# Weight transposes of the bit-linear FFN moved from the tensor engine to DMA transposes, with new layouts for `w1T` and `w2T`

A Trainium2 kernel in raw Bass, reviewed for correctness before it was run.

## The reference

~~~python
import numpy as np
import jax
import jax.numpy as jnp
def _softmax(x, axis=-1):
    return jax.nn.softmax(x, axis=axis)
def _gelu(x):
    return jax.nn.gelu(x, approximate=True)
def _silu(x):
    return jax.nn.silu(x)
def _sigmoid(x):
    return jax.nn.sigmoid(x)
def _layernorm(x, axis=-1, eps=1e-05):
    m = jnp.mean(x, axis=axis, keepdims=True)
    v = jnp.var(x, axis=axis, keepdims=True)
    return (x - m) / jnp.sqrt(v + eps)
def _scatter_add(tgt, idx, src, axis=0):
    return tgt.at[idx].add(src)
def _segment_sum(src, seg, n):
    return jax.ops.segment_sum(src, seg, n)
kernel_name = 'mk_adaln_ffn_d1_seqx_r8_f84b39'
def setup_inputs(seed: int=0):
    np.random.seed(seed)
    _w = jnp.asarray
    def _rec_inputs():
        import jax
        import jax.numpy as jnp
        _rk = jax.random.key(seed)
        x = -8.015e-05 + 0.9999 * jax.random.normal(jax.random.fold_in(_rk, 1), (16, 128, 256), jnp.float32)
        _lenS = 128 - jax.random.randint(jax.random.fold_in(_rk, 7), (16,), 0, max(1, 128 // 4) + 1, jnp.int32)
        _lenS2 = 128 - jax.random.randint(jax.random.fold_in(_rk, 8), (16,), 0, max(1, 128 // 4) + 1, jnp.int32)
        cond_1024 = 0.00191187 + 0.999416 * jax.random.normal(jax.random.fold_in(_rk, 11), (16, 128), jnp.float32)
        return (x, cond_1024)
    x, cond_1024 = _rec_inputs()
    def _L0_cond_setup():
        import jax, jax.numpy as jnp
        import numpy as np
        B, N, V_DIM, Q_DIM = (32, 100, 256, 128)
        key = jax.random.key(seed)
        k1, k2, k3, k4 = jax.random.split(key, 4)
        v = jax.random.normal(k1, (B, N, V_DIM), dtype=jnp.float32)
        q = jax.random.normal(k2, (B, Q_DIM), dtype=jnp.float32)
        W3 = jax.random.normal(k3, (Q_DIM, V_DIM), dtype=jnp.float32) * (1.0 / np.sqrt(Q_DIM))
        b3 = jnp.zeros((V_DIM,), dtype=jnp.float32)
        W2 = jax.random.normal(k4, (V_DIM, V_DIM), dtype=jnp.float32) * (1.0 / np.sqrt(V_DIM))
        b2 = jnp.zeros((V_DIM,), dtype=jnp.float32)
        return {'v': v, 'q': q, 'W3': W3, 'b3': b3, 'W2': W2, 'b2': b2}
    _L0_cond_all = _L0_cond_setup()
    _L0_cond_in = {k: v for k, v in _L0_cond_all.items() if k in ('W3', 'b3', 'W2', 'b2')}
    del _L0_cond_all
    def _L0_ffn_setup():
        import jax, jax.numpy as jnp
        import numpy as np
        EPS = 1e-05
        def _act_quant(x):
            scale = 127.0 / jnp.clip(jnp.max(jnp.abs(x), axis=-1, keepdims=True), EPS)
            return jnp.clip(jnp.round(x * scale), -128.0, 127.0) / scale
        def _weight_quant(w):
            scale = 1.0 / jnp.clip(jnp.mean(jnp.abs(w)), EPS)
            return jnp.clip(jnp.round(w * scale), -1.0, 1.0) / scale
        def _bitlinear(x, w):
            xq = x + jax.lax.stop_gradient(_act_quant(x) - x)
            wq = w + jax.lax.stop_gradient(_weight_quant(w) - w)
            return jnp.einsum('bsd,hd->bsh', xq, wq)
        key = jax.random.key(seed)
        k1, k2, k3 = jax.random.split(key, 3)
        B, S, D, H = (4, 512, 256, 1024)
        x = jax.random.normal(k1, (B, S, D), dtype=jnp.float32)
        w1 = jax.random.normal(k2, (H, D), dtype=jnp.float32) * (1.0 / np.sqrt(D))
        w2 = jax.random.normal(k3, (D, H), dtype=jnp.float32) * (1.0 / np.sqrt(H))
        return {'x': x, 'w1': w1, 'w2': w2}
    _L0_ffn_all = _L0_ffn_setup()
    _L0_ffn_in = {k: v for k, v in _L0_ffn_all.items() if k in ('w1', 'w2')}
    del _L0_ffn_all
    return {'x': x, 'cond_1024': cond_1024, 'L0_cond_W3': _L0_cond_in['W3'], 'L0_cond_b3': _L0_cond_in['b3'], 'L0_cond_W2': _L0_cond_in['W2'], 'L0_cond_b2': _L0_cond_in['b2'], 'L0_ffn_w1': _L0_ffn_in['w1'], 'L0_ffn_w2': _L0_ffn_in['w2']}
def reference(x, cond_1024, L0_cond_W3, L0_cond_b3, L0_cond_W2, L0_cond_b2, L0_ffn_w1, L0_ffn_w2):
    import jax
    import jax.numpy as jnp
    def _L0_cond_ref(v, q, W3, b3, W2, b2):
        import jax, jax.numpy as jnp
        import numpy as np
        B, N, V_DIM, Q_DIM = (32, 100, 256, 128)
        q_emb = jax.nn.relu(q @ W3 + b3)
        n = v.shape[1]
        v_sum = jnp.sum(v, axis=1, keepdims=True)
        x = (n * v + v_sum) * q_emb[:, None, :]
        return jax.nn.relu(x @ W2 + b2)
    def _L0_ffn_ref(x, w1, w2):
        import jax, jax.numpy as jnp
        import numpy as np
        EPS = 1e-05
        def _act_quant(x):
            scale = 127.0 / jnp.clip(jnp.max(jnp.abs(x), axis=-1, keepdims=True), EPS)
            return jnp.clip(jnp.round(x * scale), -128.0, 127.0) / scale
        def _weight_quant(w):
            scale = 1.0 / jnp.clip(jnp.mean(jnp.abs(w)), EPS)
            return jnp.clip(jnp.round(w * scale), -1.0, 1.0) / scale
        def _bitlinear(x, w):
            xq = x + jax.lax.stop_gradient(_act_quant(x) - x)
            wq = w + jax.lax.stop_gradient(_weight_quant(w) - w)
            return jnp.einsum('bsd,hd->bsh', xq, wq)
        h = _bitlinear(x, w1)
        h = jax.nn.gelu(h)
        return _bitlinear(h, w2)
    x = x + _L0_ffn_ref(_L0_cond_ref(x, cond_1024, L0_cond_W3, L0_cond_b3, L0_cond_W2, L0_cond_b2), L0_ffn_w1, L0_ffn_w2)
    return x
_drawn_inputs = setup_inputs
def setup_inputs(seed=0):
    import zlib
    import numpy as np
    out = dict(_drawn_inputs(seed))
    spreads = {'L0_cond_b3': (0.0, 0.1), 'L0_cond_b2': (0.0, 0.1)}
    factors = {}
    for name, (base, spread) in spreads.items():
        noise = np.random.default_rng([zlib.crc32(name.encode()), seed]).standard_normal(out[name].shape)
        drawn = base * np.exp(spread * noise) if base else spread * noise
        out[name] = jnp.asarray(drawn.astype(out[name].dtype))
    for name, factor in factors.items():
        out[name] = (out[name] * factor).astype(out[name].dtype)
    return out
~~~

## The kernel before

This version passed the check below.

~~~python
import concourse.bass as bass
from concourse import mybir
from contextlib import ExitStack
def adaln_bit_ffn_kernel(
    nc: bass.Bass,
    x: bass.AP,
    cond: bass.AP,
    cond_w3: bass.AP,
    cond_b3: bass.AP,
    cond_w2: bass.AP,
    cond_b2: bass.AP,
    ffn_w1: bass.AP,
    ffn_w2: bass.AP,
    out: bass.AP,
):
    fp32 = mybir.dt.float32
    bf16 = mybir.dt.bfloat16
    fp16 = mybir.dt.float16
    ALU = mybir.AluOpType
    ACT = mybir.ActivationFunctionType
    AX = mybir.AxisListType
    B, N, D = x.shape
    Q = cond.shape[1]
    H = ffn_w1.shape[0]
    P = 128
    C = D // P
    K = H // P
    KH = K // 2
    HH = H // 2
    W = H * D
    EPS = 1e-5
    QMAX = 127.0
    Y_BASE = 128.0
    G_BASE = 1536.0
    W_BASE = 1.5 * 2.0 ** 23
    H_BANK = 512
    U = 2
    PAIRS = B // U
    Y_LAG, YT_LAG = 2, 4
    XT_SLOTS = 3
    G_LAG, O_LAG = 3, 4
    G_SLOTS, O_SLOTS = 4, 2
    B_PEEL = 4
    LAST = (B - 1) % G_SLOTS
    W_TOTAL_AT = [4, 6]
    WARM_UP = 8
    X_LOADS = [(0, 2), (2, 4), (4, 6), (6, 8), (8, 12), (12, B)]
    ctx = ExitStack()
    with ctx:
        def sb(name, shape, dt):
            return ctx.enter_context(nc.sbuf_tensor(name, shape, dt))
        def sem(name):
            return ctx.enter_context(nc.semaphore(name))
        x_sb = sb("x_sb", [P, B, D], fp32)
        cond_sb = sb("cond_sb", [B + C, Q], fp32)
        condT = sb("condT", [Q, B + C], fp32)
        cw3 = sb("cw3", [Q, D], fp32)
        cw2 = sb("cw2", [P, C, D], fp32)
        cb2 = sb("cb2", [P, D], fp32)
        w1_f = sb("w1_f", [P, K * D], fp32)
        w2_f = sb("w2_f", [P, C * H], fp32)
        w1_q = sb("w1_q", [P, K, D], bf16)
        w2_q = sb("w2_q", [P, C, H], bf16)
        w1T = sb("w1T", [P, C, H], bf16)
        w2T = sb("w2T", [P, K, D], bf16)
        abs_scratch = sb("abs_scratch", [P, 2, K * D], fp32)
        ident = sb("ident", [P, P], fp32)
        ident_bf = sb("ident_bf", [P, P], bf16)
        ident_h = sb("ident_h", [P, P], fp16)
        ones = sb("ones", [P, P], fp32)
        minus_base = sb("minus_base", [P, 1], fp32)
        q = sb("q", [P, B, C], fp32)
        n_q = sb("n_q", [P, B, C], fp32)
        x_sum = sb("x_sum", [P, 2, U, C], fp32)
        x_sum_q = sb("x_sum_q", [P, 2, U, C], fp32)
        w_rows = sb("w_rows", [P, 2], fp32)
        w_mean = sb("w_mean", [P, 2], fp32)
        w_neg = sb("w_neg", [P, 2], fp32)
        w_inv = sb("w_inv", [P, 2], fp32)
        xxT = sb("xxT", [P, XT_SLOTS, U, C, N], fp32)
        y = sb("y", [P, 2, U, D], fp32)
        y_max = sb("y_max", [P, 2, U], fp32)
        y_step = sb("y_step", [P, B], fp32)
        y_inv = sb("y_inv", [P, 2, U], fp32)
        yq = sb("yq", [P, 2, U, D], bf16)
        yqT = sb("yqT", [P, C, B * N], bf16)
        h_scale = sb("h_scale", [P, B], fp32)
        g = sb("g", [P, G_SLOTS, H], fp32)
        g_max = sb("g_max", [P, G_SLOTS], fp32)
        g_step = sb("g_step", [P, G_SLOTS], fp32)
        g_inv = sb("g_inv", [P, G_SLOTS], fp32)
        o_scale = sb("o_scale", [P, B], fp32)
        gq = sb("gq", [P, G_SLOTS, H], fp16)
        half_max = sb("half_max", [P, 2], fp32)
        gqT = sb("gqT", [P, G_SLOTS, K, N], bf16)
        banks = ctx.enter_context(nc.psum_tensor("banks", [P, 8, H_BANK], fp32))
        xT_ps = [banks[:, s, :].rearrange("p (u c n) -> p u c n", u=U, c=C) for s in (0, 1)]
        y_ps = [banks[:, s, :].rearrange("p (u d) -> p u d", u=U) for s in (2, 3)]
        yqT_ps = [banks[:, s, 0:U * D // 2].bitcast(bf16) for s in (4, 5)]
        w1T_ps = [banks[:, s, :].bitcast(bf16) for s in (6, 7)]
        w2T_ps = [banks[:, s, :].bitcast(bf16) for s in (2, 3)]
        small_ps = banks[:, 7, :]
        h_ps = [banks[:, 6:8, :], banks[:, 0:2, :]]
        gT_ps = [banks[:, s, :].bitcast(fp16) for s in (4, 5)]
        o_ps = [banks[:, s, 0:D] for s in (2, 3)]
        x_in = [sem(f"x_in{n}") for n in range(len(X_LOADS))]
        cond_in, cw3_in, cw2_in, cb2_in = (sem(n) for n in ("cond_in", "cw3_in", "cw2_in", "cb2_in"))
        w1_in, w2_in, stored = sem("w1_in"), sem("w2_in"), sem("stored")
        zeroed, ident_ok, ident16_ok, ones_ok = (sem(n) for n in ("zeroed", "ident_ok", "ident16_ok", "ones_ok"))
        condT_ps_ok, condT_ok, q_ps_ok, q_ok, n_q_ok = (
            sem(n) for n in ("condT_ps_ok", "condT_ok", "q_ps_ok", "q_ok", "n_q_ok"))
        w_rows_ok = [sem("w1_rows_ok"), sem("w2_rows_ok")]
        w_total_ok, w_mean_ok, w_inv_ok, w_clip_ok, w_based_ok = (
            sem(n) for n in ("w_total_ok", "w_mean_ok", "w_inv_ok", "w_clip_ok", "w_based_ok"))
        w_q_ok, wT_ps_ok, wT_act, wT_dve = (sem(n) for n in ("w_q_ok", "wT_ps_ok", "wT_act", "wT_dve"))
        xT_ps_ok, x_sum_ok, x_sum_q_ok, xxT_ok = (sem(n) for n in ("xT_ps_ok", "x_sum_ok", "x_sum_q_ok", "xxT_ok"))
        y_ps_ok, y_ok = sem("y_ps_ok"), sem("y_ok")
        y_step_ok, y_inv_ok, yq_ok, yqT_ps_ok, yqT_ok, h_scale_ok = (
            sem(n) for n in ("y_step_ok", "y_inv_ok", "yq_ok", "yqT_ps_ok", "yqT_ok", "h_scale_ok"))
        h_ok, g_ok, g_max_ok, g_step_ok, g_inv_ok, gq_ok = (
            sem(n) for n in ("h_ok", "g_ok", "g_max_ok", "g_step_ok", "g_inv_ok", "gq_ok"))
        gT_ps_ok, gqT_ok = sem("gT_ps_ok"), sem("gqT_ok")
        h_half_ok, g_half_ok, half_max_ok, gq_half_ok, gT_half_ok, gqT_half_ok = (
            sem(n) for n in ("h_half_ok", "g_half_ok", "half_max_ok", "gq_half_ok", "gT_half_ok", "gqT_half_ok"))
        o_scale_ok, o_ps_ok, o_ok = sem("o_scale_ok"), sem("o_ps_ok"), sem("o_ok")
        waited = sem("waited")
        block = ctx.enter_context(nc.Block())
        def wait_apart(eng, s, value):
            eng.wait_ge(s, value)
            eng.sem_inc(waited, 1)
        def store_one(eng, t):
            eng.wait_ge(o_ok, O_SLOTS + t + 1)
            eng.dma_start(out[t:t + 1].rearrange("b n d -> n b d"), x_sb[:, t:t + 1, :]).then_inc(stored, 16)
        def early(t, n):
            return isinstance(t, int) and t < n
        @block.sync
        def _(sp):
            def load_x(n):
                a, b = X_LOADS[n]
                sp.dma_start(x_sb[:, a:b, :], x[a:b].rearrange("b n d -> n b d")).then_inc(x_in[n], 16)
            load_x(0)
            sp.dma_start(cw3[:, :], cond_w3).then_inc(cw3_in, 16)
            load_x(1)
            load_x(2)
            load_x(3)
            sp.dma_start(w1_f[:, :].rearrange("p (k d) -> p k d", k=K),
                         ffn_w1.rearrange("(k p) d -> p k d", p=P)).then_inc(w1_in, 16)
            load_x(4)
            sp.dma_start(w2_f[:, :].rearrange("p (c h) -> p c h", c=C),
                         ffn_w2.rearrange("(c p) h -> p c h", p=P)).then_inc(w2_in, 16)
            load_x(5)
            with sp.Fori(0, B - B_PEEL - (U - 1), U) as t:
                sp.wait_ge(o_ok, O_SLOTS + t + U)
                sp.dma_start(out[bass.ds(t, U)].rearrange("b n d -> n b d"),
                             x_sb[:, bass.ds(t, U), :]).then_inc(stored, 16)
            for t in range(B - B_PEEL, B, 2):
                store_one(sp, t)
            sp.wait_ge(stored, 16 * ((B - B_PEEL) // U + B_PEEL))
        @block.gpsimd
        def _(pool):
            nc.gpsimd.memset(ident[:, :], 0.0).then_inc(zeroed, 1)
            pool.wait_ge(zeroed, 1)
            nc.gpsimd.affine_select(out=ident[:, :], in_=ident[:, :], compare_op=ALU.not_equal, fill=1.0,
                                    base=0, pattern=[[-1, P]], channel_multiplier=1).then_inc(ident_ok, 1)
            def y_integers(p):
                pool.wait_ge(y_inv_ok, p + 1)
                if p >= 2:
                    pool.wait_ge(yqT_ps_ok, p - 1)
                for u in range(U):
                    last = nc.gpsimd.tensor_scalar(yq[:, p % 2, u, :], y[:, p % 2, u, :], y_inv[:, p % 2, u:u + 1],
                                                   Y_BASE, ALU.mult, ALU.add)
                last.then_inc(yq_ok, 1)
            def w_based(n, w_f):
                pool.wait_ge(w_clip_ok, n + 1)
                nc.gpsimd.tensor_scalar(w_f[:, :], w_f[:, :], w_inv[:, n:n + 1], W_BASE,
                                        ALU.mult, ALU.add).then_inc(w_based_ok, 1)
            def w_integers(n, w_f, w_q):
                pool.wait_ge(w_based_ok, n + 1)
                nc.gpsimd.tensor_scalar(w_q, w_f[:, :], -W_BASE, 1.0, ALU.add, ALU.mult).then_inc(w_q_ok, 1)
            def g_integers(t, s):
                pool.wait_ge(g_inv_ok, t + 1)
                if not early(t, G_SLOTS):
                    wait_apart(pool, gT_ps_ok, t + 1 - G_SLOTS)
                nc.gpsimd.tensor_scalar(gq[:, s, :], g[:, s, :], g_inv[:, s:s + 1], G_BASE,
                                        ALU.mult, ALU.add).then_inc(gq_ok, 1)
            y_integers(0)
            y_integers(1)
            w_based(0, w1_f)
            y_integers(2)
            w_integers(0, w1_f, w1_q[:, :, :].rearrange("p k d -> p (k d)"))
            y_integers(3)
            w_based(1, w2_f)
            y_integers(4)
            w_integers(1, w2_f, w2_q[:, :, :].rearrange("p c h -> p (c h)"))
            y_integers(5)
            y_integers(6)
            g_integers(0, 0)
            y_integers(7)
            for t in range(1, B_PEEL):
                g_integers(t, t)
            with pool.Fori(B_PEEL, B - B_PEEL - 3, G_SLOTS) as i:
                for u in range(G_SLOTS):
                    g_integers(i + u, u)
            for t in range(B - B_PEEL, B - 1):
                g_integers(t, t % G_SLOTS)
            pool.wait_ge(g_inv_ok, B)
            pool.wait_ge(gT_ps_ok, B - G_SLOTS)
            nc.gpsimd.tensor_scalar(gq[:, LAST, HH:H], g[:, LAST, HH:H], g_inv[:, LAST:LAST + 1], G_BASE,
                                    ALU.mult, ALU.add).then_inc(gq_ok, 1)
        @block.scalar
        def _(act):
            act.dma_start(cond_sb[0:B, :], cond).then_inc(cond_in, 16)
            act.dma_start(cond_sb[B:B + C, :], cond_b3.rearrange("(c d) -> c d", c=C)).then_inc(cond_in, 16)
            act.dma_start(cw2[:, :, :], cond_w2.rearrange("(c p) e -> p c e", p=P)).then_inc(cw2_in, 16)
            act.dma_start(cb2[:, :], cond_b2.rearrange("(o e) -> o e", o=1).broadcast_to([P, D])).then_inc(cb2_in, 16)
            nc.scalar.preload_act_table(ACT.Gelu_apprx_tanh)
            def scaled_x(p):
                act.wait_ge(x_sum_q_ok, p + 1)
                if p == 0:
                    act.wait_ge(n_q_ok, 1)
                if p >= XT_SLOTS:
                    act.wait_ge(y_ps_ok, p + 1 - XT_SLOTS)
                for u in range(U):
                    for c in range(C):
                        last = nc.scalar.activation(xxT[:, p % XT_SLOTS, u, c, :], xT_ps[p % 2][:, u, c, :], ACT.Identity,
                                                    scale=n_q[:, U * p + u, c:c + 1], bias=x_sum_q[:, p % 2, u, c:c + 1])
                    last.then_inc(xxT_ok, 1)
            def turned_y(p):
                act.wait_ge(yqT_ps_ok, p + 1)
                nc.scalar.activation(
                    yqT[:, :, U * p * N:U * (p + 1) * N].rearrange("p c (u n) -> p u c n", u=U),
                    yqT_ps[p % 2].rearrange("p (u c n) -> p u c n", u=U, c=C),
                    ACT.Relu, bias=minus_base[:, :]).then_inc(yqT_ok, 1)
            def w_abs(n, w_f, w_in):
                act.wait_ge(w_in, 16)
                nc.scalar.activation(abs_scratch[:, n, :], w_f[:, :], ACT.Abs,
                                     accum_out=w_rows[:, n:n + 1]).then_inc(w_rows_ok[n], 1)
            def w_turned(n, wT_part, wT_ps):
                act.wait_ge(wT_ps_ok, n + 1)
                nc.scalar.copy(wT_part, wT_ps[0]).then_inc(wT_act, 1)
            for j in range(PAIRS):
                if j == 3:
                    w_abs(0, w1_f, w1_in)
                if j == PAIRS - 1:
                    w_turned(0, w1T[:, 0, :], w1T_ps)
                scaled_x(j)
                if j == 4:
                    w_abs(1, w2_f, w2_in)
                if j >= YT_LAG:
                    turned_y(j - YT_LAG)
            def gelu(t, s):
                act.wait_ge(h_ok, t + 1)
                if not early(t, G_SLOTS):
                    act.wait_ge(gq_ok, t + 1 - G_SLOTS)
                nc.scalar.activation(g[:, s, :], h_ps[s % 2].rearrange("p b n -> p (b n)"), ACT.Gelu_apprx_tanh,
                                     scale=h_scale[:, bass.ds(t, 1)]).then_inc(g_ok, 1)
            def turned_g(t, s):
                act.wait_ge(gT_ps_ok, t + 1)
                nc.scalar.activation(gqT[:, s, :, :].rearrange("p k n -> p (k n)"), gT_ps[s % 2], ACT.Copy,
                                     bias=-G_BASE).then_inc(gqT_ok, 1)
            act.wait_ge(h_scale_ok, 1)
            gelu(0, 0)
            turned_y(PAIRS - 4)
            gelu(1, 1)
            turned_y(PAIRS - 3)
            turned_y(PAIRS - 2)
            gelu(2, 2)
            w_turned(1, w2T[:, 0:KH, :].rearrange("p k d -> p (k d)"), w2T_ps)
            turned_y(PAIRS - 1)
            turned_g(0, 0)
            gelu(3, 3)
            act.wait_ge(h_scale_ok, 2)
            with act.Fori(B_PEEL, B - B_PEEL - 3, G_SLOTS) as i:
                for u in range(G_SLOTS):
                    turned_g(i + u - G_LAG, (u - G_LAG) % G_SLOTS)
                    gelu(i + u, u)
            for i in range(B - B_PEEL, B - 1):
                turned_g(i - G_LAG, (i - G_LAG) % G_SLOTS)
                gelu(i, i % G_SLOTS)
            turned_g(B - 1 - G_LAG, (B - 1 - G_LAG) % G_SLOTS)
            act.wait_ge(h_half_ok, 1)
            act.wait_ge(gq_ok, B - G_SLOTS)
            nc.scalar.activation(g[:, LAST, 0:HH], h_ps[LAST % 2][:, 0, :], ACT.Gelu_apprx_tanh,
                                 scale=h_scale[:, B - 1:B]).then_inc(g_half_ok, 1)
            act.wait_ge(h_ok, B)
            nc.scalar.activation(g[:, LAST, HH:H], h_ps[LAST % 2][:, 1, :], ACT.Gelu_apprx_tanh,
                                 scale=h_scale[:, B - 1:B]).then_inc(g_ok, 1)
            for t in range(B - G_LAG, B - 1):
                turned_g(t, t % G_SLOTS)
            act.wait_ge(gT_half_ok, 1)
            nc.scalar.activation(gqT[:, LAST, 0:KH, :].rearrange("p k n -> p (k n)"), gT_ps[1][:, 0:HH], ACT.Copy,
                                 bias=-G_BASE).then_inc(gqT_half_ok, 1)
            for t in range(B - B_PEEL + 1, B, 2):
                store_one(act, t)
        @block.vector
        def _(dve):
            nc.vector.memset(ones[:, :], 1.0).then_inc(ones_ok, 1)
            nc.vector.memset(minus_base[:, :], -Y_BASE)
            dve.wait_ge(ident_ok, 1)
            nc.vector.tensor_copy(ident_bf[:, :], ident[:, :]).then_inc(ident16_ok, 1)
            nc.vector.tensor_copy(ident_h[:, :], ident[:, :]).then_inc(ident16_ok, 1)
            def sums_of_x(p):
                dve.wait_ge(xT_ps_ok, p + 1)
                if p >= 2:
                    dve.wait_ge(x_sum_q_ok, p - 1)
                nc.vector.tensor_reduce(x_sum[:, p % 2], xT_ps[p % 2], AX.X, ALU.add).then_inc(x_sum_ok, 1)
            def sums_times_q(p):
                dve.wait_ge(x_sum_ok, p + 1)
                if p >= 2:
                    dve.wait_ge(xxT_ok, U * (p - 1))
                nc.vector.tensor_tensor(out=x_sum_q[:, p % 2], in0=x_sum[:, p % 2], in1=q[:, U * p:U * (p + 1), :],
                                        op=ALU.mult).then_inc(x_sum_q_ok, 1)
            dve.wait_ge(condT_ps_ok, 1)
            nc.vector.tensor_copy(condT[:, :], small_ps[:, 0:B + C]).then_inc(condT_ok, 1)
            sums_of_x(0)
            dve.wait_ge(condT_ok, 1)
            dve.wait_ge(q_ps_ok, 1)
            for c in range(C):
                nc.vector.tensor_scalar(q[:, :, c], small_ps[:, (c + 2) * B:(c + 3) * B], condT[:, B + c:B + c + 1], 0.0,
                                        ALU.add, ALU.max).then_inc(q_ok, 1)
            dve.wait_ge(q_ok, C)
            nc.vector.tensor_scalar(n_q[:, :, :], q[:, :, :], float(N), None, ALU.mult).then_inc(n_q_ok, 1)
            sums_times_q(0)
            def y_and_scale(p):
                s = p % 2
                dve.wait_ge(y_ps_ok, p + 1)
                if p >= 2:
                    dve.wait_ge(yq_ok, p - 1)
                for u in range(U):
                    nc.vector.tensor_tensor_reduce(out=y[:, s, u, :], in0=y_ps[s][:, u, :], in1=cb2[:, :], scale=1.0,
                                                   scalar=EPS, op0=ALU.add, op1=ALU.max,
                                                   accum_out=y_max[:, s, u:u + 1]).then_inc(y_ok, 1)
                dve.wait_ge(y_ok, U * (p + 1))
                nc.vector.tensor_scalar(y_step[:, U * p:U * (p + 1)], y_max[:, s, :], 1.0 / QMAX, None,
                                        ALU.mult).then_inc(y_step_ok, 1)
                dve.wait_ge(y_step_ok, p + 1)
                nc.vector.reciprocal(y_inv[:, s, :], y_step[:, U * p:U * (p + 1)]).then_inc(y_inv_ok, 1)
            def w_scale_and_clip(n, w_f):
                dve.wait_ge(w_total_ok, n + 1)
                nc.vector.tensor_scalar(w_mean[:, n:n + 1], small_ps[:, 4 * B + n:4 * B + n + 1], 1.0 / W, EPS,
                                        ALU.mult, ALU.max).then_inc(w_mean_ok, 1)
                dve.wait_ge(w_mean_ok, n + 1)
                nc.vector.tensor_scalar(w_neg[:, n:n + 1], w_mean[:, n:n + 1], -1.0, None, ALU.mult)
                nc.vector.reciprocal(w_inv[:, n:n + 1], w_mean[:, n:n + 1]).then_inc(w_inv_ok, 1)
                dve.wait_ge(w_inv_ok, n + 1)
                nc.vector.tensor_scalar(w_f[:, :], w_f[:, :], w_mean[:, n:n + 1], w_neg[:, n:n + 1],
                                        ALU.min, ALU.max).then_inc(w_clip_ok, 1)
            def w_turned(n, wT_part, wT_ps):
                dve.wait_ge(wT_ps_ok, n + 1)
                nc.vector.tensor_copy(wT_part, wT_ps[1]).then_inc(wT_dve, 1)
            def scale_of_h(a, b):
                dve.wait_ge(y_step_ok, b)
                nc.vector.tensor_scalar(h_scale[:, U * a:U * b], y_step[:, U * a:U * b], w_mean[:, 0:1], None,
                                        ALU.mult).then_inc(h_scale_ok, 1)
            dve.sem_inc(o_ok, O_SLOTS)
            for j in range(1, PAIRS):
                if j == PAIRS - 1:
                    w_turned(0, w1T[:, 1, :], w1T_ps)
                sums_of_x(j)
                sums_times_q(j)
                if j in W_TOTAL_AT:
                    w_scale_and_clip(W_TOTAL_AT.index(j), [w1_f, w2_f][W_TOTAL_AT.index(j)])
                if j == PAIRS - 1:
                    scale_of_h(0, PAIRS - 3)
                if j == Y_LAG:
                    dve.wait_ge(cb2_in, 16)
                if j >= Y_LAG:
                    y_and_scale(j - Y_LAG)
            def g_largest(t, s):
                dve.wait_ge(g_ok, t + 1)
                nc.vector.tensor_reduce(g_max[:, s:s + 1], g[:, s, :], AX.X, ALU.max,
                                        apply_absolute_value=True).then_inc(g_max_ok, 1)
            def g_scale(t, s):
                dve.wait_ge(g_max_ok, t + 1)
                nc.vector.tensor_scalar(g_step[:, s:s + 1], g_max[:, s:s + 1], EPS, 1.0 / QMAX,
                                        ALU.max, ALU.mult).then_inc(g_step_ok, 1)
                dve.wait_ge(g_step_ok, t + 1)
                nc.vector.reciprocal(g_inv[:, s:s + 1], g_step[:, s:s + 1]).then_inc(g_inv_ok, 1)
                nc.vector.tensor_scalar(o_scale[:, bass.ds(t, 1)], g_step[:, s:s + 1], w_mean[:, 1:2], None,
                                        ALU.mult).then_inc(o_scale_ok, 1)
            def output(t, s):
                dve.wait_ge(o_ps_ok, t + 1)
                dve.wait_ge(o_scale_ok, t + 1)
                x_t = x_sb[:, bass.ds(t, 1), :].rearrange("p b d -> p (b d)")
                nc.vector.scalar_tensor_tensor(out=x_t, in0=o_ps[s % O_SLOTS], scalar=o_scale[:, bass.ds(t, 1)],
                                               in1=x_t, op0=ALU.mult, op1=ALU.add).then_inc(o_ok, 1)
            y_and_scale(PAIRS - 2)
            for i in range(B_PEEL):
                g_largest(i, i)
                g_scale(i, i)
                if i == 0:
                    y_and_scale(PAIRS - 1)
                    scale_of_h(PAIRS - 3, PAIRS)
                if i == 1:
                    w_turned(1, w2T[:, KH:K, :].rearrange("p k d -> p (k d)"), w2T_ps)
            with dve.Fori(B_PEEL, B - B_PEEL - 3, G_SLOTS) as i:
                for u in range(G_SLOTS):
                    g_largest(i + u, u)
                    output(i + u - O_LAG, u)
                    g_scale(i + u, u)
            for i in range(B - B_PEEL, B - 1):
                g_largest(i, i % G_SLOTS)
                output(i - O_LAG, i % G_SLOTS)
                g_scale(i, i % G_SLOTS)
            dve.wait_ge(g_half_ok, 1)
            nc.vector.tensor_reduce(half_max[:, 0:1], g[:, LAST, 0:HH], AX.X, ALU.max,
                                    apply_absolute_value=True).then_inc(half_max_ok, 1)
            dve.wait_ge(g_ok, B)
            nc.vector.tensor_reduce(half_max[:, 1:2], g[:, LAST, HH:H], AX.X, ALU.max,
                                    apply_absolute_value=True).then_inc(half_max_ok, 1)
            output(B - 1 - O_LAG, LAST)
            dve.wait_ge(half_max_ok, 2)
            nc.vector.tensor_tensor(out=g_max[:, LAST:LAST + 1], in0=half_max[:, 0:1], in1=half_max[:, 1:2],
                                    op=ALU.max).then_inc(g_max_ok, 1)
            g_scale(B - 1, LAST)
            dve.wait_ge(g_inv_ok, B)
            dve.wait_ge(gT_ps_ok, B - G_SLOTS)
            nc.vector.tensor_scalar(gq[:, LAST, 0:HH], g[:, LAST, 0:HH], g_inv[:, LAST:LAST + 1], G_BASE,
                                    ALU.mult, ALU.add).then_inc(gq_half_ok, 1)
            for t in range(B - O_LAG, B - 2):
                output(t, t % G_SLOTS)
            dve.wait_ge(gT_ps_ok, B)
            nc.vector.tensor_scalar(gqT[:, LAST, KH:K, :].rearrange("p k n -> p (k n)"), gT_ps[0][:, 0:HH], -G_BASE,
                                    None, ALU.add).then_inc(gqT_ok, 1)
            for t in range(B - 2, B):
                output(t, t % G_SLOTS)
        @block.tensor
        def _(pe):
            def turn_x(p):
                for n, (a, b) in enumerate(X_LOADS):
                    if a == U * p:
                        pe.wait_ge(x_in[n], 16)
                if p >= 2:
                    pe.wait_ge(xxT_ok, U * (p - 1))
                for u in range(U):
                    for c in range(C):
                        last = nc.tensor.transpose(xT_ps[p % 2][:, u, c, :], x_sb[:, U * p + u, c * P:(c + 1) * P],
                                                   ident[:, :])
                last.then_inc(xT_ps_ok, 1)
            def y_product(p, tiles=range(U)):
                if p >= 2:
                    pe.wait_ge(y_ok, U * (p - 1))
                for u in tiles:
                    pe.wait_ge(xxT_ok, U * p + u + 1)
                    for c in range(C):
                        last = nc.tensor.matmul(y_ps[p % 2][:, u, :], xxT[:, p % XT_SLOTS, u, c, :], cw2[:, c, :],
                                                start=c == 0, stop=c == C - 1)
                if U - 1 in tiles:
                    last.then_inc(y_ps_ok, 1)
            def turn_y(p):
                pe.wait_ge(yq_ok, p + 1)
                if p >= 2:
                    pe.wait_ge(yqT_ok, p - 1)
                for u in range(U):
                    for c in range(C):
                        at = (u * C + c) * N
                        last = nc.tensor.transpose(yqT_ps[p % 2][:, at:at + N], yq[:, p % 2, u, c * P:(c + 1) * P],
                                                   ident_bf[:, :])
                last.then_inc(yqT_ps_ok, 1)
            def w_total(n):
                pe.wait_ge(w_rows_ok[n], 1)
                if n == 0:
                    pe.wait_ge(q_ok, C)
                if n == 1:
                    pe.wait_ge(w_mean_ok, 1)
                nc.tensor.matmul(small_ps[:, 4 * B + n:4 * B + n + 1], ones[:, :], w_rows[:, n:n + 1],
                                 start=True, stop=True).then_inc(w_total_ok, 1)
            def turn_w1():
                pe.wait_ge(w_q_ok, 1)
                pe.wait_ge(w_mean_ok, 2)
                for c in range(C):
                    for k in range(K):
                        last = nc.tensor.transpose(w1T_ps[c][:, k * P:(k + 1) * P], w1_q[:, k, c * P:(c + 1) * P],
                                                   ident_bf[:, :])
                last.then_inc(wT_ps_ok, 1)
            def turn_w2():
                pe.wait_ge(w_q_ok, 2)
                pe.wait_ge(y_ok, B)
                for k in range(K):
                    for c in range(C):
                        at = (k % KH) * D + c * P
                        last = nc.tensor.transpose(w2T_ps[k // KH][:, at:at + P], w2_q[:, c, k * P:(k + 1) * P],
                                                   ident_bf[:, :])
                last.then_inc(wT_ps_ok, 1)
            def turn_cond():
                pe.wait_ge(cond_in, 32)
                nc.tensor.transpose(small_ps[:, 0:B + C], cond_sb[:, :], ident[0:B + C, 0:B + C]).then_inc(condT_ps_ok, 1)
            def q_product():
                pe.wait_ge(condT_ok, 1)
                pe.wait_ge(cw3_in, 16)
                for c in range(C):
                    at = (c + 2) * B
                    last = nc.tensor.matmul(small_ps[:, at:at + B], cw3[:, c * P:(c + 1) * P], condT[:, 0:B],
                                            start=True, stop=True)
                last.then_inc(q_ps_ok, 1)
            pe.wait_ge(ones_ok, 1)
            for _ in range(WARM_UP):
                nc.tensor.matmul(banks[:, 6, 0:P], ones[:, :], ones[:, :], start=True, stop=True)
            pe.wait_ge(ident_ok, 1)
            turn_cond()
            turn_x(0)
            q_product()
            turn_x(1)
            pe.wait_ge(ident16_ok, 2)
            pe.wait_ge(cw2_in, 16)
            y_product(0, [0])
            for j in range(2, PAIRS):
                turn_x(j)
                if j == PAIRS - 1:
                    turn_w1()
                if j in W_TOTAL_AT:
                    y_product(j - Y_LAG, [0])
                    w_total(W_TOTAL_AT.index(j))
                y_product(j - Y_LAG, [1] if j == Y_LAG or j in W_TOTAL_AT else range(U))
                if j >= YT_LAG:
                    turn_y(j - YT_LAG)
            def h_product(t, s):
                if not early(t, 2):
                    pe.wait_ge(g_ok, t - 1)
                for c in range(C):
                    for n in range(H // H_BANK):
                        last = nc.tensor.matmul(h_ps[s % 2][:, n, :], yqT[:, c, bass.ds(t * N, N)],
                                                w1T[:, c, n * H_BANK:(n + 1) * H_BANK], start=c == 0, stop=c == C - 1)
                last.then_inc(h_ok, 1)
            def turn_g(t, s):
                pe.wait_ge(gq_ok, t + 1)
                for k in range(K):
                    last = nc.tensor.transpose(gT_ps[s % 2][:, k * N:(k + 1) * N], gq[:, s, k * P:(k + 1) * P],
                                               ident_h[:, :])
                last.then_inc(gT_ps_ok, 1)
            def o_product(t, s):
                pe.wait_ge(gqT_ok, t + 1)
                pe.wait_ge(o_ok, t + 1)
                for k in range(K):
                    last = nc.tensor.matmul(o_ps[s % O_SLOTS], gqT[:, s, k, :], w2T[:, k, :],
                                            start=k == 0, stop=k == K - 1)
                last.then_inc(o_ps_ok, 1)
            pe.wait_ge(wT_act, 1)
            pe.wait_ge(wT_dve, 1)
            h_product(0, 0)
            y_product(PAIRS - 2)
            turn_y(PAIRS - 4)
            pe.wait_ge(xxT_ok, B)
            h_product(1, 1)
            y_product(PAIRS - 1)
            turn_y(PAIRS - 3)
            turn_y(PAIRS - 2)
            h_product(2, 2)
            turn_w2()
            turn_y(PAIRS - 1)
            pe.wait_ge(yqT_ok, PAIRS - 1)
            turn_g(0, 0)
            h_product(3, 3)
            pe.wait_ge(yqT_ok, PAIRS)
            pe.wait_ge(wT_act, 2)
            pe.wait_ge(wT_dve, 2)
            with pe.Fori(B_PEEL, B - B_PEEL - 3, G_SLOTS) as i:
                for u in range(G_SLOTS):
                    turn_g(i + u - G_LAG, (u - G_LAG) % G_SLOTS)
                    h_product(i + u, u)
                    o_product(i + u - O_LAG, (u - O_LAG) % G_SLOTS)
            for i in range(B - B_PEEL, B - 1):
                turn_g(i - G_LAG, (i - G_LAG) % G_SLOTS)
                h_product(i, i % G_SLOTS)
                o_product(i - O_LAG, (i - O_LAG) % G_SLOTS)
            turn_g(B - 1 - G_LAG, (B - 1 - G_LAG) % G_SLOTS)
            pe.wait_ge(g_ok, B - 2)
            for n, done in enumerate([h_half_ok, h_ok]):
                for c in range(C):
                    last = nc.tensor.matmul(h_ps[LAST % 2][:, n, :], yqT[:, c, (B - 1) * N:B * N],
                                            w1T[:, c, n * H_BANK:(n + 1) * H_BANK], start=c == 0, stop=c == C - 1)
                last.then_inc(done, 1)
            for t in range(B - 1 - O_LAG, B - 2):
                o_product(t, t % G_SLOTS)
                if t + 2 <= B - 2:
                    turn_g(t + 2, (t + 2) % G_SLOTS)
            pe.wait_ge(gq_half_ok, 1)
            for k in range(KH):
                last = nc.tensor.transpose(gT_ps[1][:, k * N:(k + 1) * N], gq[:, LAST, k * P:(k + 1) * P], ident_h[:, :])
            last.then_inc(gT_half_ok, 1)
            pe.wait_ge(gq_ok, B)
            pe.wait_ge(gqT_ok, B - 1)
            for k in range(KH):
                last = nc.tensor.transpose(gT_ps[0][:, k * N:(k + 1) * N], gq[:, LAST, (KH + k) * P:(KH + k + 1) * P],
                                           ident_h[:, :])
            last.then_inc(gT_ps_ok, 1)
            o_product(B - 2, (B - 2) % G_SLOTS)
            pe.wait_ge(o_ok, B)
            for half, done in enumerate([gqT_half_ok, gqT_ok]):
                pe.wait_ge(done, B if half else 1)
                for k in range(half * KH, (half + 1) * KH):
                    last = nc.tensor.matmul(o_ps[LAST % O_SLOTS], gqT[:, LAST, k, :], w2T[:, k, :],
                                            start=k == 0, stop=k == K - 1)
            last.then_inc(o_ps_ok, 1)
_INS = ['x', 'cond_1024', 'L0_cond_W3', 'L0_cond_b3', 'L0_cond_W2', 'L0_cond_b2', 'L0_ffn_w1', 'L0_ffn_w2']
_OUT = ((16, 128, 256), 'float32')
def kernel(**inputs):
    import numpy as _np
    import concourse.bacc as _bacc
    from concourse import mybir as _mybir
    from concourse.bass_utils import run_bass_kernel_spmd as _run
    nc = _bacc.Bacc("TRN2", target_bir_lowering=False, num_devices=1)
    arrays, args = {}, []
    for name in _INS:
        a = _np.ascontiguousarray(inputs[name])
        arrays[f"in_{name}_dram"] = a
        args.append(nc.dram_tensor(f"in_{name}_dram", a.shape, _mybir.dt.from_np(a.dtype), kind="ExternalInput").ap())
    shape, dtype = _OUT
    args.append(nc.dram_tensor("out_dram", shape, _mybir.dt.from_np(_np.dtype(dtype)), kind="ExternalOutput").ap())
    adaln_bit_ffn_kernel(nc, *args)
    r = _run(nc, [arrays], core_ids=[0])
    return r.results[0]["out_dram"]
~~~

## The change

The ternary FFN weights used to be turned by 32 PE transposes through PSUM, then copied out by ScalarE and VectorE. This version has the sync queue turn `w1_q` and `w2_q` directly from SBUF to SBUF with one DMA transpose each. It stores the result in block order (`[P, K, C, P]` and `[P, C, K, P]`), so each transpose writes one contiguous 3-D destination. The matmuls then read strided moving operands, and PE, ScalarE and VectorE are relieved of the turning work.

~~~diff
--- before.py
+++ after.py
@@ -60,10 +60,10 @@
         w1_f = sb("w1_f", [P, K * D], fp32)
         w2_f = sb("w2_f", [P, C * H], fp32)
         w1_q = sb("w1_q", [P, K, D], bf16)
         w2_q = sb("w2_q", [P, C, H], bf16)
-        w1T = sb("w1T", [P, C, H], bf16)
-        w2T = sb("w2T", [P, K, D], bf16)
+        w1T = sb("w1T", [P, K, C, P], bf16)
+        w2T = sb("w2T", [P, C, K, P], bf16)
         abs_scratch = sb("abs_scratch", [P, 2, K * D], fp32)
         ident = sb("ident", [P, P], fp32)
         ident_bf = sb("ident_bf", [P, P], bf16)
         ident_h = sb("ident_h", [P, P], fp16)
@@ -109,8 +109,9 @@
         zeroed, ident_ok, ident16_ok, ones_ok = (sem(n) for n in ("zeroed", "ident_ok", "ident16_ok", "ones_ok"))
         condT_ps_ok, condT_ok, q_ps_ok, q_ok, n_q_ok = (
             sem(n) for n in ("condT_ps_ok", "condT_ok", "q_ps_ok", "q_ok", "n_q_ok"))
         w_rows_ok = [sem("w1_rows_ok"), sem("w2_rows_ok")]
+        wT_in = [sem("w1T_in"), sem("w2T_in")]
         w_total_ok, w_mean_ok, w_inv_ok, w_clip_ok, w_based_ok = (
             sem(n) for n in ("w_total_ok", "w_mean_ok", "w_inv_ok", "w_clip_ok", "w_based_ok"))
         w_q_ok, wT_ps_ok, wT_act, wT_dve = (sem(n) for n in ("w_q_ok", "wT_ps_ok", "wT_act", "wT_dve"))
         xT_ps_ok, x_sum_ok, x_sum_q_ok, xxT_ok = (sem(n) for n in ("xT_ps_ok", "x_sum_ok", "x_sum_q_ok", "xxT_ok"))
@@ -148,8 +149,12 @@
             load_x(4)
             sp.dma_start(w2_f[:, :].rearrange("p (c h) -> p c h", c=C),
                          ffn_w2.rearrange("(c p) h -> p c h", p=P)).then_inc(w2_in, 16)
             load_x(5)
+            sp.wait_ge(w_q_ok, 1)
+            sp.dma_start_transpose(w1T[:, :, :, :].rearrange("p k c d -> p (k c) d"), w1_q[:, :, :].rearrange("p k d -> p (k d)")).then_inc(wT_in[0], 16)
+            sp.wait_ge(w_q_ok, 2)
+            sp.dma_start_transpose(w2T[:, :, :, :].rearrange("p c k d -> p (c k) d"), w2_q[:, :, :].rearrange("p c h -> p (c h)")).then_inc(wT_in[1], 16)
             with sp.Fori(0, B - B_PEEL - (U - 1), U) as t:
                 sp.wait_ge(o_ok, O_SLOTS + t + U)
                 sp.dma_start(out[bass.ds(t, U)].rearrange("b n d -> n b d"),
                              x_sb[:, bass.ds(t, U), :]).then_inc(stored, 16)
@@ -240,10 +245,8 @@
                 nc.scalar.copy(wT_part, wT_ps[0]).then_inc(wT_act, 1)
             for j in range(PAIRS):
                 if j == 3:
                     w_abs(0, w1_f, w1_in)
-                if j == PAIRS - 1:
-                    w_turned(0, w1T[:, 0, :], w1T_ps)
                 scaled_x(j)
                 if j == 4:
                     w_abs(1, w2_f, w2_in)
                 if j >= YT_LAG:
@@ -264,9 +267,8 @@
             gelu(1, 1)
             turned_y(PAIRS - 3)
             turned_y(PAIRS - 2)
             gelu(2, 2)
-            w_turned(1, w2T[:, 0:KH, :].rearrange("p k d -> p (k d)"), w2T_ps)
             turned_y(PAIRS - 1)
             turned_g(0, 0)
             gelu(3, 3)
             act.wait_ge(h_scale_ok, 2)
@@ -353,10 +355,8 @@
                 nc.vector.tensor_scalar(h_scale[:, U * a:U * b], y_step[:, U * a:U * b], w_mean[:, 0:1], None,
                                         ALU.mult).then_inc(h_scale_ok, 1)
             dve.sem_inc(o_ok, O_SLOTS)
             for j in range(1, PAIRS):
-                if j == PAIRS - 1:
-                    w_turned(0, w1T[:, 1, :], w1T_ps)
                 sums_of_x(j)
                 sums_times_q(j)
                 if j in W_TOTAL_AT:
                     w_scale_and_clip(W_TOTAL_AT.index(j), [w1_f, w2_f][W_TOTAL_AT.index(j)])
@@ -390,10 +390,8 @@
                 g_scale(i, i)
                 if i == 0:
                     y_and_scale(PAIRS - 1)
                     scale_of_h(PAIRS - 3, PAIRS)
-                if i == 1:
-                    w_turned(1, w2T[:, KH:K, :].rearrange("p k d -> p (k d)"), w2T_ps)
             with dve.Fori(B_PEEL, B - B_PEEL - 3, G_SLOTS) as i:
                 for u in range(G_SLOTS):
                     g_largest(i + u, u)
                     output(i + u - O_LAG, u)
@@ -505,10 +503,8 @@
             pe.wait_ge(cw2_in, 16)
             y_product(0, [0])
             for j in range(2, PAIRS):
                 turn_x(j)
-                if j == PAIRS - 1:
-                    turn_w1()
                 if j in W_TOTAL_AT:
                     y_product(j - Y_LAG, [0])
                     w_total(W_TOTAL_AT.index(j))
                 y_product(j - Y_LAG, [1] if j == Y_LAG or j in W_TOTAL_AT else range(U))
@@ -519,9 +515,9 @@
                     pe.wait_ge(g_ok, t - 1)
                 for c in range(C):
                     for n in range(H // H_BANK):
                         last = nc.tensor.matmul(h_ps[s % 2][:, n, :], yqT[:, c, bass.ds(t * N, N)],
-                                                w1T[:, c, n * H_BANK:(n + 1) * H_BANK], start=c == 0, stop=c == C - 1)
+                                                w1T[:, n * KH:(n + 1) * KH, c, :], start=c == 0, stop=c == C - 1)
                 last.then_inc(h_ok, 1)
             def turn_g(t, s):
                 pe.wait_ge(gq_ok, t + 1)
                 for k in range(K):
@@ -531,13 +527,13 @@
             def o_product(t, s):
                 pe.wait_ge(gqT_ok, t + 1)
                 pe.wait_ge(o_ok, t + 1)
                 for k in range(K):
-                    last = nc.tensor.matmul(o_ps[s % O_SLOTS], gqT[:, s, k, :], w2T[:, k, :],
+                    last = nc.tensor.matmul(o_ps[s % O_SLOTS], gqT[:, s, k, :], w2T[:, :, k, :],
                                             start=k == 0, stop=k == K - 1)
                 last.then_inc(o_ps_ok, 1)
-            pe.wait_ge(wT_act, 1)
-            pe.wait_ge(wT_dve, 1)
+            pe.wait_ge(wT_in[0], 16)
+            pe.wait_ge(w_mean_ok, 2)
             h_product(0, 0)
             y_product(PAIRS - 2)
             turn_y(PAIRS - 4)
             pe.wait_ge(xxT_ok, B)
@@ -545,16 +541,14 @@
             y_product(PAIRS - 1)
             turn_y(PAIRS - 3)
             turn_y(PAIRS - 2)
             h_product(2, 2)
-            turn_w2()
             turn_y(PAIRS - 1)
             pe.wait_ge(yqT_ok, PAIRS - 1)
             turn_g(0, 0)
             h_product(3, 3)
             pe.wait_ge(yqT_ok, PAIRS)
-            pe.wait_ge(wT_act, 2)
-            pe.wait_ge(wT_dve, 2)
+            pe.wait_ge(wT_in[1], 16)
             with pe.Fori(B_PEEL, B - B_PEEL - 3, G_SLOTS) as i:
                 for u in range(G_SLOTS):
                     turn_g(i + u - G_LAG, (u - G_LAG) % G_SLOTS)
                     h_product(i + u, u)
@@ -567,9 +561,9 @@
             pe.wait_ge(g_ok, B - 2)
             for n, done in enumerate([h_half_ok, h_ok]):
                 for c in range(C):
                     last = nc.tensor.matmul(h_ps[LAST % 2][:, n, :], yqT[:, c, (B - 1) * N:B * N],
-                                            w1T[:, c, n * H_BANK:(n + 1) * H_BANK], start=c == 0, stop=c == C - 1)
+                                            w1T[:, n * KH:(n + 1) * KH, c, :], start=c == 0, stop=c == C - 1)
                 last.then_inc(done, 1)
             for t in range(B - 1 - O_LAG, B - 2):
                 o_product(t, t % G_SLOTS)
                 if t + 2 <= B - 2:
@@ -588,9 +582,9 @@
             pe.wait_ge(o_ok, B)
             for half, done in enumerate([gqT_half_ok, gqT_ok]):
                 pe.wait_ge(done, B if half else 1)
                 for k in range(half * KH, (half + 1) * KH):
-                    last = nc.tensor.matmul(o_ps[LAST % O_SLOTS], gqT[:, LAST, k, :], w2T[:, k, :],
+                    last = nc.tensor.matmul(o_ps[LAST % O_SLOTS], gqT[:, LAST, k, :], w2T[:, :, k, :],
                                             start=k == 0, stop=k == K - 1)
             last.then_inc(o_ps_ok, 1)
 _INS = ['x', 'cond_1024', 'L0_cond_W3', 'L0_cond_b3', 'L0_cond_W2', 'L0_cond_b2', 'L0_ffn_w1', 'L0_ffn_w2']
 _OUT = ((16, 128, 256), 'float32')
~~~

## The check

The check is the build for the chip, then a run in the instruction-level simulator with its race detector on. The run must end, and the outputs must be finite and agree with the reference within bounds. The ways it can end:

A. it passes
B. a data race: two accesses to the same memory (SBUF, PSUM or DRAM) that nothing orders, a PSUM bank conflict among them
C. a semaphore race: a wait that different increments can meet, or an increment or clear that is not ordered with a wait and can change what the wait sees
D. deadlock or hang: instructions wait on each other for ever, whether the build finds the cycle, the simulator stops, or the run times out
E. NaN or inf turns up in an output or on the way
F. wrong values: finite, but they differ from the reference by more than the check allows
G. a read of memory that was never written or still holds another tile's data, or an access out of bounds
H. the build refuses the kernel: no space, an operand or instruction that the hardware rules do not allow, or a check of the builder such as low-precision accumulation
I. the chip stops the program with an error

## The review, before the run

**Layout of w1T.** `w1_q[p,k,d]` holds w1[128k+p, d]. Flattened over `(k d)`, column 128·(2k+c)+j is d = 128c+j. The transpose in blocks of 128 gives `w1T[j,k,c,p]` = w1[128k+p, 128c+j]. The operand `w1T[:, n * KH:(n + 1) * KH, c, :]` then yields 4×128 = 512 columns in h order, with d chunk c on the partitions. That matches `yqT[:, c, ...]`.

**Layout of w2T.** The flattened `(c h)` column is 128·(8c+k)+j, so `w2T[j,c,k,p]` = w2[128c+p, 128k+j]. `w2T[:, :, k, :]` gives 256 columns in d order with h chunk k on the partitions. All four matmul sites were changed consistently. The split tail uses the same slices.

**DMA transpose rules.** The data is bf16, with 128 source partitions and an SBUF destination. The call is issued from SP, so it is HWDGE. Both transposes are on one stream and no other engine transposes by DMA. The Trainium skill's DMA page forbids concurrent transposing streams, and there is only one here, so on that point this is safe.

**Ordering of the transposes.** SP waits `w_q_ok` 1 and 2, which Pool raises on the two `w_integers` in order. Neither `w1_q` nor `w2_q` is written again. Each DMA has its own semaphore. PE waits `wT_in[0]` at 16 before `h_product(0, 0)` and `wT_in[1]` at 16 before the loop holding the first `o_product`. These are full counts.

**Banks 6 and 7.** `h_product(0)` overwrites `small_ps`. The removed `turn_w1` guarded this with `w_mean_ok` 2, and that wait now stands directly before `h_product(0, 0)`. The earlier q reads are covered by `q_ok` in `w_total(0)`.

**Banks 2 and 3.** This is the riskiest removal, because `turn_w2` carried `pe.wait_ge(y_ok, B)`. `o_product(0)` and `o_product(1)`, the first new writers of banks 2 and 3, must follow VectorE's last reads of `y_ps[0]` and `y_ps[1]`. The waits of `o_product(0)` do not prove both: `gqT_ok` 1 descends from `g_scale(0)`, which precedes `y_and_scale(PAIRS - 1)`. However, PE runs `turn_y(PAIRS - 1)` earlier, and that waits `yq_ok` 8. The chain behind it is `y_ok` 16, `y_step_ok` 8, `y_inv_ok` 8, Pool's `y_integers(7)`, `yq_ok` 8. The ordering therefore survives.

**Other order that the dropped waits supplied.**
- `h_product(0..3)` read yqT pairs 0 and 1; `turn_y(3)` has already waited `yqT_ok` 2.
- `h_product(1)` in banks 0-1 keeps `xxT_ok` B.
- `turn_g(0)` in bank 4 keeps `yqT_ok` 7; `turn_g(1)` in bank 5 follows `yqT_ok` 8.
- `turn_g(2)` follows `o_product(0)`, which waits `gqT_ok` 1.
- VectorE's y buffer keeps its `yq_ok` wait, and ScalarE's `xxT` slots keep `y_ps_ok`.

**Deadlock.** SP issues every load before its first new wait. `w_q_ok` 2 needs Pool past `y_integers(4)`, hence VectorE and PE through j = 6. None of that depends on `wT_in`. SP's output stores queue behind the transposes, but PE needs the second transpose before any output exists. After `h_product(0)` the chain `y_product(6)`, `turn_y(4)`, `y_integers(6)`, `g_integers(0)`, `y_integers(7)`, `turn_y(7)` closes without a cycle. `wT_ps_ok`, `wT_act` and `wT_dve` have no remaining executed waits.

**Space and numerics.** Each transposed tensor is still 2048 bf16 per partition. Ternary integers are moved exactly, and the accumulation order over c and k is unchanged. The destination is fully written, so there is no uninitialised read.

**Least trusted place.** This is the pair of `dma_start_transpose` calls: a 2-D `[128, 2048]` SBUF source into a 3-D `[128, 16, 128]` destination. The builder must accept the form and order blocks as `(block, column)`. The same kind of doubt applies to a moving operand `[P, 4, 128]` against an output `[P, 512]`. Free sizes agree (512 and 256), and the steps of 256 and 1024 elements are ordinary. Both forms look natural, but nothing in the kernel before used them.

A 80%, B 3%, C 1%, D 2%, E 1%, F 4%, G 1%, H 7%, I 1%.

Forecast: A.

## The result

The version passed the check.

## An earlier try

An earlier version of this change failed with a semaphore race:

~~~text
SemaphoreRace: SP (I-64) increments semaphore 124:wT_in from 16 to 32 and is not ordered after PE (I-854)'s wait for it >= 16, which can be met by SP (I-62) (incremented it to 16) and also by this update: on hardware the wait may pass after either.
~~~

From that version to this one:

~~~diff
--- before.py
+++ after.py
@@ -110,7 +110,7 @@
         condT_ps_ok, condT_ok, q_ps_ok, q_ok, n_q_ok = (
             sem(n) for n in ("condT_ps_ok", "condT_ok", "q_ps_ok", "q_ok", "n_q_ok"))
         w_rows_ok = [sem("w1_rows_ok"), sem("w2_rows_ok")]
-        wT_in = sem("wT_in")
+        wT_in = [sem("w1T_in"), sem("w2T_in")]
         w_total_ok, w_mean_ok, w_inv_ok, w_clip_ok, w_based_ok = (
             sem(n) for n in ("w_total_ok", "w_mean_ok", "w_inv_ok", "w_clip_ok", "w_based_ok"))
         w_q_ok, wT_ps_ok, wT_act, wT_dve = (sem(n) for n in ("w_q_ok", "wT_ps_ok", "wT_act", "wT_dve"))
@@ -151,9 +151,9 @@
                          ffn_w2.rearrange("(c p) h -> p c h", p=P)).then_inc(w2_in, 16)
             load_x(5)
             sp.wait_ge(w_q_ok, 1)
-            sp.dma_start_transpose(w1T[:, :, :, :].rearrange("p k c d -> p (k c) d"), w1_q[:, :, :].rearrange("p k d -> p (k d)")).then_inc(wT_in, 16)
+            sp.dma_start_transpose(w1T[:, :, :, :].rearrange("p k c d -> p (k c) d"), w1_q[:, :, :].rearrange("p k d -> p (k d)")).then_inc(wT_in[0], 16)
             sp.wait_ge(w_q_ok, 2)
-            sp.dma_start_transpose(w2T[:, :, :, :].rearrange("p c k d -> p (c k) d"), w2_q[:, :, :].rearrange("p c h -> p (c h)")).then_inc(wT_in, 16)
+            sp.dma_start_transpose(w2T[:, :, :, :].rearrange("p c k d -> p (c k) d"), w2_q[:, :, :].rearrange("p c h -> p (c h)")).then_inc(wT_in[1], 16)
             with sp.Fori(0, B - B_PEEL - (U - 1), U) as t:
                 sp.wait_ge(o_ok, O_SLOTS + t + U)
                 sp.dma_start(out[bass.ds(t, U)].rearrange("b n d -> n b d"),
@@ -531,7 +531,7 @@
                     last = nc.tensor.matmul(o_ps[s % O_SLOTS], gqT[:, s, k, :], w2T[:, :, k, :],
                                             start=k == 0, stop=k == K - 1)
                 last.then_inc(o_ps_ok, 1)
-            pe.wait_ge(wT_in, 16)
+            pe.wait_ge(wT_in[0], 16)
             pe.wait_ge(w_mean_ok, 2)
             h_product(0, 0)
             y_product(PAIRS - 2)
@@ -547,7 +547,7 @@
             turn_g(0, 0)
             h_product(3, 3)
             pe.wait_ge(yqT_ok, PAIRS)
-            pe.wait_ge(wT_in, 32)
+            pe.wait_ge(wT_in[1], 16)
             with pe.Fori(B_PEEL, B - B_PEEL - 3, G_SLOTS) as i:
                 for u in range(G_SLOTS):
                     turn_g(i + u - G_LAG, (u - G_LAG) % G_SLOTS)
~~~

## Which parts matter

Each of these was run through the same check:

- the change without its part at lines 152 to 245 (from `with sp.Fori(0, B - B_PEEL - (U - 1), U) as t:`) of the kernel before: was refused by the build ("AssertionError: tensor_copy free size mismatch: AP[0] has 256 elements per partition, AP[1] has 1024 elements per partition /   line 602, in kernel: adaln_bit_ffn_kernel(nc, *args) /   line 211, in adaln_bit_ffn_kernel: @block.scalar")
- the change without its part at lines 509 to 523 (from `if j == PAIRS - 1:`) of the kernel before: was refused by the build ("IndexError: slice (Some(0), Some(512), None) for dimension 2 is out of range [0, 2] for [128, 8, 2, 128] /   line 606, in kernel: adaln_bit_ffn_kernel(nc, *args) /   line 425, in adaln_bit_ffn_kernel: @block.tensor")
- the change without its part at lines 555 to 592 (from `pe.wait_ge(wT_act, 2)`) of the kernel before: was refused by the build ("IndexError: slice (Some(0), Some(512), None) for dimension 2 is out of range [0, 2] for [128, 8, 2, 128] /   line 605, in kernel: adaln_bit_ffn_kernel(nc, *args) /   line 425, in adaln_bit_ffn_kernel: @block.tensor")

## Why

**Completion of the two transposes.** SP issues both without waiting for the first to land; it waits only `sp.wait_ge(w_q_ok, 1)` and `sp.wait_ge(w_q_ok, 2)`. PE reads `w1T` after `pe.wait_ge(wT_in[0], 16)` and `w2T` after `pe.wait_ge(wT_in[1], 16)`.

The earlier try decides this place. It used one `wT_in` with waits for 16 and 32, and failed because SP's increment from 16 to 32 was "not ordered after PE (I-854)'s wait for it >= 16". The Trainium skill's DMA page explains the danger: a DMA counts up to 16 in parts from its engines, so early parts of a second transfer can fill the count for the first. With one semaphore per DMA, only that DMA can meet each wait.

**Layouts.** `w1_q` is flattened as `(k d)`, so its 128-column blocks run k outer, c inner, which is the order of `w1T` as `[P, K, C, P]`. `w2_q` is flattened as `(c h)`, which gives `[P, C, K, P]`. The slices `w1T[:, n * KH:(n + 1) * KH, c, :]` and `w2T[:, :, k, :]` give 4×128 = 512 and 2×128 = 256 columns. The passing values confirm this block order in the simulator. A destination with c and k exchanged for one weight, and its matmul slices exchanged with it, would keep every size and give wrong numbers (not run).

The three partial versions were all refused by the build, each because code for the old layout met a new tensor. One kept a ScalarE copy into `w1T[:, 0, :]`, now 256 elements, from 1024. The other two kept a 512-wide slice on a dimension of size 2. They show that the sites left out in these three must change with the layout. They say nothing about the waits.

**Banks 6 and 7.** `h_product(0, 0)` overwrites `small_ps`, from which VectorE reads the second weight total at j = 6. The deleted `turn_w1()` call held `pe.wait_ge(w_mean_ok, 2)`; the change puts that line directly before `h_product(0, 0)`. `wT_in[0]` would not replace it, since it depends only on the first weight's `w_q_ok`. Dropping it would leave that read and the write unordered (not run).

**Banks 2 and 3.** The deleted `turn_w2()` held `pe.wait_ge(y_ok, B)`, which kept later writes away from `y_ps`. `o_product(0)` is now the first new writer of bank 2. PE has by then run `turn_y(PAIRS - 1)`, which waits `yq_ok` 8. Pool raises that after `y_inv_ok` 8, which VectorE raises after `y_step_ok` 8 and `y_ok` 16. So every read of `y_ps` is done. `gqT_ok` 1, which `o_product(0)` waits, leads to the same chain, because ScalarE runs `turned_y(PAIRS - 1)`, which waits `yqT_ps_ok` 8, before `turned_g(0)`. The path behind it through VectorE's `g_scale(0)` would not by itself prove every read of `y_ps` done, because VectorE runs `g_scale(0)` before `y_and_scale(PAIRS - 1)`, which reads bank 3; for bank 2, which `o_product(0)` writes, it is enough, because `y_and_scale(PAIRS - 2)` comes before `g_scale(0)`.

**Progress.** The second transpose needs `w_q_ok` 2, reached through Pool's `y_integers(4)` and work at j = 6 on VectorE and PE. PE waits on `wT_in` only after its j loop, so there is no cycle. SP's output stores come after its transposes, but no wait of PE, Pool, ScalarE or VectorE depends on a store.

**Not settled.** No run removes `w_mean_ok` 2 or breaks the `yq_ok` chain alone. That these two carry the order is a reading of the code, consistent with the pass under the race detector. No timing is shown, so any gain is open.

## On a chip

The simulator pass does not show that the crossbar on a chip accepts this SBUF-to-SBUF form and places the 16 blocks the same way, nor how long the transposes take. The Trainium skill's DMA page lists 2-byte data, an SBUF destination and an SP or ACT queue as required, and says corruption arises between two transposing streams; by the code there is only one such stream. No chip run is shown.

## The review in hindsight

The forecast was right. The step that decided it was asking what each deleted call had also been ordering. The review saw that `turn_w2` carried `pe.wait_ge(y_ok, B)` and found a surviving chain through `turn_y(PAIRS - 1)` and `yq_ok` 8. It did the same for `w_mean_ok` 2 before `h_product(0, 0)`.

It also checked that "Each DMA has its own semaphore" and that the waits were full counts, which is the very point on which the earlier try failed. Its least trusted place, the accepted form and block order of the transposes, could not be closed from the kernel before; the run closed it for the build and the simulator. One step was incomplete: it held that the waits of `o_product(0)` do not prove the order, looking at VectorE's order behind `gqT_ok` 1, while ScalarE's order puts `turned_y(PAIRS - 1)` before `turned_g(0)`. The conclusion stands without it.

## What to carry to other kernels

When a change deletes a stage, list every wait inside it and find, for each, what now orders the next writer of the same banks; a wait may have protected more than the stage itself. Give each DMA that can be in flight its own semaphore where a wait is for one of them and not for the total of all, since a threshold of 16 on a shared one can be met by increments of another transfer. When a tensor's layout changes, change every producer and consumer together, and check by hand any exchange that keeps the sizes equal, because a size check cannot see it.
